# A change to a kernel

A Trainium2 kernel in raw Bass. Each change is traced through the code before it is run; then its result is given, and at the end why.

## The inputs

From the reference program:

~~~python
kernel_name = 'mk_macaron_d1_jaxref_r4_3b79d4'
_drawn_inputs = setup_inputs
def setup_inputs(seed: int=0):
    np.random.seed(seed)
    _w = jnp.asarray
    def _L0_attn_setup():
        import jax, jax.numpy as jnp
        import numpy as np
        from jax import lax
        B, T, HID, NH = (4, 512, 256, 16)
        D = HID // NH
        LN_EPS = 1e-05
        NORM_EPS = 1e-06
        key = jax.random.key(seed)
        ks = jax.random.split(key, 3)
        s = 0.02
        return {'x': jax.random.normal(ks[0], (B, T, HID), jnp.float32), 'ln_g': jnp.ones((HID,), jnp.float32), 'ln_b': jnp.zeros((HID,), jnp.float32), 'w_qkvb': jax.random.normal(ks[1], (HID, 4 * HID), jnp.float32) * s, 'b_qkvb': jnp.zeros((4 * HID,), jnp.float32), 'w_out': jax.random.normal(ks[2], (HID, HID), jnp.float32) * s, 'b_out': jnp.zeros((HID,), jnp.float32)}
    _L0_attn_in = _L0_attn_setup()
    def _L0_ffn_setup():
        import jax, jax.numpy as jnp
        import numpy as np
        D_IN, D_HID = (256, 1024)
        def _ternary(key, shape):
            return jax.random.randint(key, shape, -1, 2).astype(jnp.float32)
        def _tlin(x, w, s):
            return jnp.einsum('bsi,oi->bso', x, w) * s
        key = jax.random.key(seed)
        ks = jax.random.split(key, 12)
        inv = lambda fan: 1.0 / np.sqrt(fan).astype(np.float32)
        return {'x': jax.random.normal(ks[0], (4, 512, D_IN), dtype=jnp.float32), 'w1_w': _ternary(ks[1], (D_HID, D_IN)), 'w1_s': jax.random.uniform(ks[2], (D_HID,), dtype=jnp.float32) * inv(D_IN), 'w2_w': _ternary(ks[3], (D_HID, D_IN)), 'w2_s': jax.random.uniform(ks[4], (D_HID,), dtype=jnp.float32) * inv(D_IN), 'h1_w': _ternary(ks[5], (D_HID, D_HID)), 'h1_s': jax.random.uniform(ks[6], (D_HID,), dtype=jnp.float32) * inv(D_HID), 'h2_w': _ternary(ks[7], (D_HID, D_HID)), 'h2_s': jax.random.uniform(ks[8], (D_HID,), dtype=jnp.float32) * inv(D_HID), 'w3_w': _ternary(ks[9], (D_IN, D_HID)), 'w3_s': jax.random.uniform(ks[10], (D_IN,), dtype=jnp.float32) * inv(D_HID)}
    _L0_ffn_in = _L0_ffn_setup()
    _d = {'L0_attn_x': _L0_attn_in['x'], 'L0_attn_ln_g': _L0_attn_in['ln_g'], 'L0_attn_ln_b': _L0_attn_in['ln_b'], 'L0_attn_w_qkvb': _L0_attn_in['w_qkvb'], 'L0_attn_b_qkvb': _L0_attn_in['b_qkvb'], 'L0_attn_w_out': _L0_attn_in['w_out'], 'L0_attn_b_out': _L0_attn_in['b_out'], 'L0_ffn_w1_w': _L0_ffn_in['w1_w'], 'L0_ffn_w1_s': _L0_ffn_in['w1_s'], 'L0_ffn_w2_w': _L0_ffn_in['w2_w'], 'L0_ffn_w2_s': _L0_ffn_in['w2_s'], 'L0_ffn_h1_w': _L0_ffn_in['h1_w'], 'L0_ffn_h1_s': _L0_ffn_in['h1_s'], 'L0_ffn_h2_w': _L0_ffn_in['h2_w'], 'L0_ffn_h2_s': _L0_ffn_in['h2_s'], 'L0_ffn_w3_w': _L0_ffn_in['w3_w'], 'L0_ffn_w3_s': _L0_ffn_in['w3_s']}
    _x0 = _d['L0_attn_x']
    _d['L0_attn_x'] = jax.random.normal(jax.random.fold_in(jax.random.key(seed), 1), (4, 1024, 256), dtype=_x0.dtype)
    del _x0
    return _d
def setup_inputs(seed=0):
    import zlib
    import numpy as np
    out = dict(_drawn_inputs(seed))
    spreads = {'L0_attn_ln_g': (1.0, 0.2),
     'L0_attn_ln_b': (0.0, 0.1),
     'L0_attn_b_qkvb': (0.0, 0.1),
     'L0_attn_b_out': (0.0, 0.1)}
    factors = {}
    for name, (base, spread) in spreads.items():
        noise = np.random.default_rng([zlib.crc32(name.encode()), seed]).standard_normal(out[name].shape)
        drawn = base * np.exp(spread * noise) if base else spread * noise
        out[name] = jnp.asarray(drawn.astype(out[name].dtype))
    for name, factor in factors.items():
        out[name] = (out[name] * factor).astype(out[name].dtype)
    return out
~~~

## The kernel

This version passes the check below.

~~~python
from contextlib import ExitStack
import concourse.bass as bass
from concourse import mybir
F32 = mybir.dt.float32
F16 = mybir.dt.float16
ALU = mybir.AluOpType
ACT = mybir.ActivationFunctionType
AX = mybir.AxisListType
P = 128
B, T, HID = 4, 1024, 256
NH, D = 16, 16
FF = 1024
LN_EPS = 1e-5
NORM_EPS = 1e-6
KT_IN = HID // P
KT_FF = FF // P
SLAB_T = 128
SLABS = T // SLAB_T
N = B * SLAB_T
C = 16
CH = SLAB_T // C
HP = P // D
QUADS = P // 32
GB = KT_IN * B
GP = GB // 2
ITEMS = GP * CH
RUNS = 2 * ITEMS
COLS = KT_IN * N
HALVES = 2
HCH = CH // HALVES
HRUNS = RUNS // HALVES
RING = 4
PAR = {}
for _name, _n in (("w1_s", KT_FF), ("w2_s", KT_FF), ("h1_s", KT_FF), ("h2_s", KT_FF), ("w3_s", KT_IN),
                  ("ln_g", KT_IN), ("ln_b", KT_IN), ("b_qkvb", 4 * KT_IN), ("b_out", KT_IN)):
    PAR[_name] = (sum(n for _, n in PAR.values()), _n)
NPAR = sum(n for _, n in PAR.values())
W_AT = {}
for _name, _n in (("w1", KT_IN * FF), ("w2", KT_IN * FF), ("h1", KT_FF * FF), ("h2", KT_FF * FF), ("w3", KT_FF * HID)):
    W_AT[_name] = (sum(n for _, n in W_AT.values()), _n)
W_COLS = sum(n for _, n in W_AT.values())
W_PIECE = 2048
W_PIECES = W_COLS // W_PIECE
W_STAGES = 3
W_DONE = {name: -(-(at + n) // W_PIECE) for name, (at, n) in W_AT.items()}
KK = [(t, t) for t in range(1, C)]
QK = [(t, t + 1) for t in range(C)]
KK_AT = [HRUNS * t * (t - 1) // 2 for t in range(C + 1)]
DOTS = HALVES * (len(KK) + len(QK))
DOT_KK = [h * len(KK) for h in range(HALVES)]
DOT_QK = [HALVES * len(KK) + h * len(QK) for h in range(HALVES)]
SPLITS = DOT_QK[1] - DOT_KK[1]
PAIR_BUFFERS, HALF_BUFFERS = 4, 3
L1, L2, L3, LO = 0, 2 * KT_FF, 2 * KT_FF + 4 * KT_FF, 2 * KT_FF + 8 * KT_FF
SLOTS = LO + KT_FF
FFN_BANKS = 4
FFN_S, FFN_V = 4 * KT_FF, KT_IN
FFN_U = FFN_S + FFN_V
UNITS = 3 * KT_FF
ATT_BANKS = 2
PROJ = [2, 3, 0, 1, 6, 7, 4, 5]
ATT_USES = "SSSS" + "VV" + "SSSS" + "V" * DOTS + "VV"
U_PROJ = [0, 1, 2, 3, 6, 7, 8, 9]
U_NORM = 4
U_DOTS = 10
U_OUT = U_DOTS + DOTS
ATT_U = len(ATT_USES)
AV, AS = ATT_USES.count("V"), ATT_USES.count("S")
STEP_KNORM = 1
CHUNK_STEPS = 2 + 2 * (C - 1) + 1
ATT_STEPS = STEP_KNORM + CH * CHUNK_STEPS + 1
TICKS = 2 * SLOTS
ACT_LAG, POOL_LAG = 1, 2
E_PROJ = [2, 3, 4, 5, 8, 9, 10, 11]
E_NORM, E_KROOT = 7, 10
E_RETR = [14] + [30 + 16 * c for c in range(CH - 1)]
E_STATE = [E_RETR[0] + 14] + [e + 14 for e in E_RETR[1:]]
E_OUT = 158
LN_B = dict(sum=11, mean=12, square=15, sq_sum=16, var=21, root=27, apply=45, y_root=46, low=47)
LN_NEXT = dict(sum=50, mean=57, square=61, sq_sum=62, var=65, root=109, apply=125, y_root=126, low=127)
LN_ATT = dict(sum=129, mean=136, square=142, sq_sum=143, var=146, root=164, apply=168, y_root=172, low=174)
LN_ATT_FIRST = dict(sum=-18, mean=-15, square=-13, sq_sum=-11, var=-9, root=-4, apply=-2, y_root=4, low=8)
LN_LAST = dict(sum=0, mean=2, square=4, sq_sum=5, var=6, root=8, apply=13, low=13)
LN_SECOND = dict(sum=46, mean=48, square=50, sq_sum=51, var=54, root=60, apply=70, y_root=75, low=80)
QUARTERS = 4
SOLVE_B = {9: "offset", 10: 0, 11: 1, 12: 2, 13: 3}
BESIDE_B = {(1, "d"): "norm"}
BESIDE_NEXT = {(2, "d"): "center", (3, "d"): "offset", (3, "r"): 0, (4, "d"): 1, (4, "r"): 2, (5, "d"): 3, (6, "d"): "norm"}
BESIDE_ATT = {(7, "d"): "center"}
OUT_CHUNK, OUT_STEP = 4, 14
BOTH, ONE_FIRST, ONE_LAST = (TICKS, 0, 1, 1), (SLOTS, -18, 24, 18), (SLOTS, 0, 1, 14)
def ticks_of(slot, kind):
    slots, start, head_slots, head_ticks = kind
    def upto(x):
        if x <= head_slots:
            return start + x * head_ticks // head_slots
        rest = TICKS - start - head_ticks
        return start + head_ticks + (x - head_slots) * rest // (slots - head_slots)
    return range(upto(slot), upto(slot + 1))
def is_zero(v):
    return isinstance(v, int) and v == 0
def reads(who, j):
    return ATT_USES[:j + 1].count(who)
def dots_beside(c):
    if 1 <= c < HCH:
        return range(DOT_KK[1] + 5 * (c - 1), DOT_KK[1] + 5 * c)
    if c >= HCH:
        return range(DOT_QK[0] + 4 * (c - HCH), DOT_QK[0] + 4 * (c - HCH) + 4)
    return range(0)
TAKE_STEPS = range(5, C, 2)
PAIR_LEAD = {False: 4, True: 6}
HIGH_LEAD, LOW_LEAD = 4, 3
DOT_TICK = {DOT_KK[0] + i: E_RETR[0] + 3 + 2 * i // 3 for i in range(len(KK))}
for _c in range(CH):
    DOT_TICK.update({q: E_RETR[_c] + 3 + 3 * i // 2 for i, q in enumerate(dots_beside(_c))})
DOT_TICK.update({DOT_QK[1] + i: E_STATE[-1] + 2 + 4 * i // 5 for i in range(len(QK))})
def is_split(q):
    return DOT_KK[1] <= q < DOT_QK[1]
def dots_at(tick, split=None):
    return [q for q, e in DOT_TICK.items() if e == tick and split in (None, is_split(q))]
def dot(q):
    if q < DOT_QK[0]:
        h, j = divmod(q, len(KK))
        return (False, h) + KK[j]
    h, j = divmod(q - DOT_QK[0], len(QK))
    return (True, h) + QK[j]
def build(nc, x, w, wqkvb, wout, par, out):
    with ExitStack() as ctx:
        def sb(name, shape, dt=F32):
            return ctx.enter_context(nc.sbuf_tensor(name, shape, dt))
        def bank(name):
            return ctx.enter_context(nc.psum_tensor(name, [P, 512], F32))
        def sem(name):
            return ctx.enter_context(nc.semaphore(name))
        w_sb = sb("w_sb", [P, W_COLS], F16)
        wqkvb_sb = sb("wqkvb_sb", [P, KT_IN, 4 * HID])
        wout_sb = sb("wout_sb", [P, KT_IN, HID])
        par_sb = sb("par_sb", [P, NPAR])
        w3_half = sb("w3_half", [P, KT_IN])
        ln_gain = sb("ln_gain", [P, KT_IN])
        average = sb("average", [P, P])
        head_ones = sb("head_ones", [P, P])
        quad_ones = sb("quad_ones", [P, QUADS])
        head_minus = sb("head_minus", [P, P])
        head_ones16 = sb("head_ones16", [P, P], F16)
        head_minus16 = sb("head_minus16", [P, P], F16)
        side_ones = sb("side_ones", [P, 2])
        X = sb("X", [P, RING, KT_IN, N])
        xc = sb("xc", [P, KT_IN, N])
        xn = sb("xn", [P, KT_IN, N])
        roots = sb("roots", [P, 2, N])
        feature_sum = roots[:, 1, :]
        xn_hi = sb("xn_hi", [P, KT_IN, N], F16)
        xn_lo = sb("xn_lo", [P, KT_IN, N], F16)
        gate = sb("gate", [P, 2, N])
        hid = sb("hid", [P, 3, N])
        hid_hi = [sb(f"hid_hi{i}", [P, KT_FF, N], F16) for i in range(2)]
        hid_lo = [sb(f"hid_lo{i}", [P, KT_FF, N], F16) for i in range(2)]
        KQ = sb("KQ", [P, 2, COLS])
        V = sb("V", [P, COLS])
        beta = sb("beta", [P, COLS])
        U = sb("U", [P, COLS])
        O = sb("O", [P, COLS])
        k_sq = O
        O_in = sb("O_in", [P, COLS])
        k_raw = O_in
        NK = sb("NK", [P, HALVES, KK_AT[C]])
        stage = NK[:, :, :].rearrange("p h n -> p (h n)")
        pairs = sb("pairs", [P, PAIR_BUFFERS, N])
        pairs_hi = sb("pairs_hi", [P, HALF_BUFFERS, N], F16)
        pairs_lo = sb("pairs_lo", [P, HALF_BUFFERS, N], F16)
        qk_u = sb("qk_u", [P, N])
        KTr = sb("KTr", [P, 2, GP, 32])
        Kz = sb("Kz", [P, GP, P])
        UTr = sb("UTr", [P, GP, 32])
        Uz = sb("Uz", [P, GP, 2, 32])
        terms = sb("terms", [P, C, GB, C])
        resid = sb("resid", [P, GB, C])
        state = sb("state", [P, GB, 32])
        state_bd = sb("state_bd", [P, GB, P])
        ffn_bank = [bank(f"ffn_bank{i}") for i in range(FFN_BANKS)]
        ln_bank = bank("ln_bank")
        att_bank = [bank(f"att_bank{i}") for i in range(ATT_BANKS)]
        state_bank = bank("state_bank")
        retr_ps = state_bank[:, 0:GB * 2 * C]
        dstate_ps = state_bank[:, 256:512]
        x_loaded, par_loaded, att_w_loaded, w_staged, stored = (sem(n) for n in (
            "x_loaded", "par_loaded", "att_w_loaded", "w_staged", "stored"))
        masks_step, masks_ready, side_ready, consts_ready, state_zeroed, w_ready = (sem(n) for n in (
            "masks_step", "masks_ready", "side_ready", "consts_ready", "state_zeroed", "w_ready"))
        ln_summed, ln_filled, ln_read, ln_squared, ln_sq_summed, ln_inverted, ln_rooted, ln_normed = (sem(n) for n in (
            "ln_summed", "ln_filled", "ln_read", "ln_squared", "ln_sq_summed", "ln_inverted", "ln_rooted", "ln_normed"))
        ln_hi, ln_lo = sem("ln_hi"), sem("ln_lo")
        ffn_filled, ffn_read, ffn_added = sem("ffn_filled"), sem("ffn_read"), sem("ffn_added")
        hid_mixed, hid_hi_ready, hid_lo_ready = sem("hid_mixed"), sem("hid_hi_ready"), sem("hid_lo_ready")
        att_filled, att_read_v, att_read_s = sem("att_filled"), sem("att_read_v"), sem("att_read_s")
        att_offset, att_normed, k_rooted, y_inverted, y_rooted = (sem(n) for n in (
            "att_offset", "att_normed", "k_rooted", "y_inverted", "y_rooted"))
        y_scaled, y_added, k_ready, k_turned, pairs_made, pairs_hi_ready, pairs_ready, kz_ready = (sem(n) for n in (
            "y_scaled", "y_added", "k_ready", "k_turned", "pairs_made", "pairs_hi_ready", "pairs_ready", "kz_ready"))
        retr_ready, resid_ready, q_saved, u_turned, u_ready, dstate_ready, state_ready = (sem(n) for n in (
            "retr_ready", "resid_ready", "q_saved", "u_turned", "u_ready", "dstate_ready", "state_ready"))
        att_step, o_ready = sem("att_step"), sem("o_ready")
        def p(name, j):
            a = PAR[name][0] + j
            return par_sb[:, a:a + 1]
        def weight(name, k, m):
            at, n = W_AT[name]
            width = HID if name == "w3" else FF
            a = at + k * width + m * P
            return w_sb[:, a:a + P]
        def slab(s):
            return X[:, bass.ds(s % RING, 1), :, :].rearrange("p s k n -> p (s k) n")
        def both(ap):
            return ap.unsqueeze(1).to_broadcast([P, KT_IN, N])
        def half(ap, h):
            return ap.rearrange("p (g h r t) -> p g h r t", h=HALVES, r=2 * HCH, t=C)[:, :, h, :, :]
        def at_chunk(ap, c):
            return ap.rearrange("p (g c b t) -> p g c b t", c=CH, b=2, t=C)[:, :, c, :, :]
        def packed(ap, n):
            return ap.rearrange("p (g r w) -> p g r w", g=GP, w=n)
        def nk_row(t, c):
            row = NK[:, c // HCH, KK_AT[t]:KK_AT[t + 1]]
            return row.rearrange("p (g c b t) -> p g c b t", c=HCH, b=2, t=t)[:, :, c % HCH, :, :]
        def four(ap):
            return ap.rearrange("p (g b) t -> p g b t", b=2)
        def ffn_ps(off, j):
            return ffn_bank[(off + j) % FFN_BANKS][:, :]
        def pair(buf, q):
            w = dot(q)[3]
            return buf[:, q % buf.shape[1], 0:HRUNS * w]
        block = ctx.enter_context(nc.Block())
        FIRST, SECOND = (0, 0, 0), (1, 2, 1)
        LAST2, LAST = (2 * SLABS - 2, 0, SLABS - 2), (2 * SLABS - 1, 2, SLABS - 1)
        def calls_of(s):
            return (s * 2, 0, s + 1), (s * 2 + 1, 2, s - 1)
        def run(eng, alone, iteration, norm_only):
            second = (1, 1, "ffn1", 1, 0)
            alone(FIRST, (0, 0, "ffn1", 0, 0), second)
            iteration(0, ONE_FIRST, SECOND, None, ((2, 0, "att", None, 0), None, (3, 2, "ffn1", 2, 1), None))
            norm_only((4, 1, "att", None, 1))
            with eng.Fori(1, SLABS - 2) as s:
                a, b = calls_of(s)
                iteration(s, BOTH, a, b, (None, (s * 3 + 2, s - 1, "ffn2", b[0], s + 1), (s * 3 + 3, s + 2, "ffn1", s * 2 + 2, s + 1),
                                          (s * 3 + 4, s + 1, "att", None, s + 1)))
            s = SLABS - 2
            a, b = calls_of(s)
            iteration(s, BOTH, a, b, (None, (s * 3 + 2, s - 1, "ffn2", b[0], s + 1), None, (s * 3 + 3, s + 1, "att", None, s + 1)))
            iteration(s + 1, ONE_LAST, None, LAST2, (None, (s * 3 + 4, s, "ffn2", LAST2[0], s + 2), None, None))
            alone(LAST, (s * 3 + 5, s + 1, "ffn2", LAST[0], s + 2), None)
        def squares(job):
            ys = job[4]
            return gate if isinstance(ys, int) and ys == SLABS else xn
        def in_order(s, kind, a, b, jobs, attention, ln, ffn, lag=0):
            calls = [c for c in (a, b) if c]
            for slot in range(kind[0]):
                for tick in ticks_of(slot, kind):
                    for job, at in zip(jobs, (LN_ATT_FIRST, LN_B if a else LN_LAST, LN_NEXT, LN_ATT)):
                        if job:
                            for part in [p for p, e in at.items() if e == tick]:
                                ln(part, job)
                    attention(s, tick)
                k = slot - lag
                if k >= 0:
                    ffn(calls[k // SLOTS], k % SLOTS)
        def whole_norm(job, ln):
            for part in LN_SECOND:
                ln(part, job)
        def by_itself(call, job, second, ln, ffn, lag=0):
            whole_norm(job, ln)
            for k in range(SLOTS):
                if second:
                    for part in [p for p, e in LN_SECOND.items() if e == k]:
                        ln(part, second)
                if k >= lag:
                    ffn(call, k - lag)
        @block.sync
        def _(sp):
            def load(s, slot):
                sp.dma_start(X[:, bass.ds(slot, 1), :, :], x[:, bass.ds(s, 1), :, :]).then_inc(x_loaded, 16)
            def store(s, slot):
                sp.dma_start(out[:, bass.ds(s, 1), :, :], X[:, bass.ds(slot, 1), :, :]).then_inc(stored, 16)
            def stage_piece(i):
                if i >= W_STAGES:
                    sp.wait_ge(w_ready, i - W_STAGES + 1)
                a = i % W_STAGES * W_PIECE
                sp.dma_start(stage[:, a:a + W_PIECE], w[:, i * W_PIECE:(i + 1) * W_PIECE]).then_inc(w_staged, 16)
                sp.wait_ge(w_staged, 16 * (i + 1))
            sp.dma_start(par_sb[:, :], par).then_inc(par_loaded, 16)
            load(0, 0)
            sp.wait_ge(x_loaded, 16)
            for i in range(W_PIECES):
                stage_piece(i)
                if i == 2:
                    load(1, 1)
            sp.dma_start(wqkvb_sb[:, :, :], wqkvb).then_inc(att_w_loaded, 16)
            sp.dma_start(wout_sb[:, :, :], wout).then_inc(att_w_loaded, 16)
            for s in range(2, RING):
                sp.wait_ge(x_loaded, 16 * s)
                load(s, s)
            with sp.Fori(0, SLABS - RING) as s:
                sp.wait_ge(ffn_added, (s * 2 + 4) * FFN_V)
                store(s, s % RING)
                sp.wait_ge(stored, (s + 1) * 16)
                sp.wait_ge(x_loaded, s * 16 + 16 * RING)
                load(s + RING, s % RING)
            for s in range(SLABS - RING, SLABS):
                sp.wait_ge(ffn_added, ((2 * s + 3 if s < SLABS - 2 else SLABS + s) + 1) * FFN_V)
                store(s, s % RING)
            sp.wait_ge(stored, 16 * SLABS)
        @block.gpsimd
        def _(pool):
            pool.memset(average[:, :], 1.0 / HID).then_inc(masks_ready, 1)
            pool.memset(head_ones[:, :], 1.0).then_inc(masks_step, 1)
            pool.wait_ge(masks_step, 1)
            view = head_ones[:, :].rearrange("p (h i) -> p h i", i=D)
            pool.affine_select(out=view, in_=view, compare_op=ALU.is_ge, fill=0.0, base=0,
                               pattern=[[-D, HP], [0, D]], channel_multiplier=1).then_inc(masks_step, 1)
            pool.wait_ge(masks_step, 2)
            pool.affine_select(out=view, in_=view, compare_op=ALU.is_ge, fill=0.0, base=D - 1,
                               pattern=[[D, HP], [0, D]], channel_multiplier=-1).then_inc(masks_ready, 1)
            pool.memset(state[:, :, :], 0.0).then_inc(state_zeroed, 1)
            pool.memset(state_bd[:, :, :], 0.0).then_inc(state_ready, 1)
            pool.wait_ge(side_ready, 5)
            def ln(part, job):
                i, s, kind, n, _ = job
                if part == "sum":
                    if kind == "ffn1":
                        pool.wait_ge(x_loaded, s * 16 + 16)
                    elif kind == "ffn2":
                        pool.wait_ge(att_read_v, (s + 1) * AV)
                    else:
                        pool.wait_ge(ffn_added, (s + 1) * FFN_V if isinstance(s, int) and s < 2 else (s * 2 - 1) * FFN_V)
                    if not is_zero(i):
                        pool.wait_ge(ln_normed, i * 1)
                    pool.tensor_tensor(feature_sum.unsqueeze(1), slab(s)[:, 0:1, :], slab(s)[:, 1:2, :], ALU.add).then_inc(ln_summed, 1)
                if part == "sq_sum":
                    pool.wait_ge(ln_squared, i * 1 + 1)
                    sq = squares(job)
                    pool.tensor_tensor(feature_sum, sq[:, 0, :], sq[:, 1, :], ALU.add).then_inc(ln_sq_summed, 1)
                if part == "low" and kind != "att":
                    pool.wait_ge(ln_hi, n * 1 + 1)
                    pool.tensor_tensor(xn_lo[:, :, :], xn[:, :, :], xn_hi[:, :, :], ALU.subtract).then_inc(ln_lo, 1)
                if part == "low" and kind == "att":
                    pool.wait_ge(y_rooted, s * 1 + 1)
                    pool.tensor_tensor(xc[:, :, :], xc[:, :, :], both(roots[:, 0, :]), ALU.mult).then_inc(y_scaled, 1)
                    pool.wait_ge(y_scaled, s * 1 + 1)
                    resid = slab(s + RING)
                    pool.tensor_tensor(resid, resid, xc[:, :, :], ALU.add).then_inc(y_added, 1)
            def low(n, u):
                layer, m = divmod(u, KT_FF)
                pool.wait_ge(hid_hi_ready, n * UNITS + (u + 1))
                pool.tensor_tensor(hid_lo[layer % 2][:, m, :], hid[:, u % 3, :], hid_hi[layer % 2][:, m, :],
                                   ALU.subtract).then_inc(hid_lo_ready, 1)
            def ffn(call, k):
                n, _, _ = call
                if k < L2 and k % 2:
                    m = k // 2
                    pool.wait_ge(ffn_read, n * FFN_S + (2 * m + 2))
                    pool.tensor_tensor(hid[:, m % 3, :], hid[:, m % 3, :], gate[:, m % 2, :], ALU.mult).then_inc(hid_mixed, 1)
                    if m >= 1:
                        low(n, m - 1)
                elif k == L2:
                    low(n, KT_FF - 1)
                elif L2 <= k < LO and k % 8 == 7:
                    u = KT_FF + (k - L2) // 8 * 2
                    low(n, u)
                    low(n, u + 1)
            def make_pairs(s, q):
                of_q, h, t, w = dot(q)
                if q == 0:
                    pool.wait_ge(k_ready, s * KT_IN + KT_IN)
                if q >= PAIR_BUFFERS:
                    if is_split(q - PAIR_BUFFERS):
                        pool.wait_ge(pairs_ready, s * DOTS + (q - PAIR_BUFFERS + 1))
                    else:
                        pool.wait_ge(att_filled, s * ATT_U + (U_DOTS + q - PAIR_BUFFERS + 1))
                later = half(KQ[:, 1 if of_q else 0, :], h)[:, :, :, t:t + 1].to_broadcast([P, GP, 2 * HCH, w])
                pool.tensor_tensor(packed(pair(pairs, q), w), later, half(KQ[:, 0, :], h)[:, :, :, 0:w], ALU.mult).then_inc(pairs_made if is_split(q) else pairs_ready, 1)
            def low_pairs(s, q):
                pool.wait_ge(pairs_hi_ready, s * SPLITS + (q - DOT_KK[1] + 1))
                if is_split(q - HALF_BUFFERS):
                    pool.wait_ge(att_filled, s * ATT_U + (U_DOTS + q - HALF_BUFFERS + 1))
                pool.tensor_tensor(pair(pairs_lo, q), pair(pairs, q), pair(pairs_hi, q), ALU.subtract).then_inc(pairs_ready, 1)
            def make_kz(s, c):
                if c >= 1:
                    pool.wait_ge(dstate_ready, s * CH + c)
                pool.wait_ge(k_turned, s * CH + (c + 1))
                keys = KTr[:, c % 2, :, :].unsqueeze(2)
                pool.tensor_tensor(Kz[:, :, :].rearrange("p g (q w) -> p g q w", w=32),
                                   keys.to_broadcast([P, GP, QUADS, 32]),
                                   quad_ones[:, :].unsqueeze(1).unsqueeze(3).to_broadcast([P, GP, QUADS, 32]),
                                   ALU.mult).then_inc(kz_ready, 1)
            def attention(s, e):
                for q in dots_at(e + LOW_LEAD, True):
                    low_pairs(s, q)
                for split, lead in PAIR_LEAD.items():
                    for q in dots_at(e + lead, split):
                        make_pairs(s, q)
                for c in range(CH):
                    if e == E_RETR[c] + 3:
                        make_kz(s, c)
            def alone(call, job, second):
                by_itself(call, job, second, ln, ffn, POOL_LAG)
            def iteration(s, kind, a, b, jobs):
                in_order(s, kind, a, b, jobs, attention, ln, ffn, POOL_LAG)
            run(pool, alone, iteration, lambda job: whole_norm(job, ln))
        @block.scalar
        def _(act):
            act.wait_ge(par_loaded, 16)
            act.mul(w3_half[:, :], par_sb[:, PAR["w3_s"][0]:PAR["w3_s"][0] + KT_IN], 0.5).then_inc(consts_ready, 1)
            act.mul(ln_gain[:, :], par_sb[:, PAR["ln_g"][0]:PAR["ln_g"][0] + KT_IN],
                    (1.0 + LN_EPS) ** -0.5).then_inc(consts_ready, 1)
            act.wait_ge(consts_ready, 2)
            def ln(part, job):
                i, s, kind, _, _ = job
                if part == "square":
                    act.wait_ge(ln_read, i * 2 + 1)
                    sq = squares(job)
                    act.activation(sq[:, :, :], xc[:, :, :], ACT.Square).then_inc(ln_squared, 1)
                if part == "root":
                    act.wait_ge(ln_inverted, i * 1 + 1)
                    r = roots[:, 1 if kind == "att" else 0, :]
                    act.activation(r, r, ACT.Sqrt).then_inc(ln_rooted, 1)
                if part == "y_root" and kind == "att":
                    act.wait_ge(y_inverted, s * 1 + 1)
                    act.activation(roots[:, 0, :], roots[:, 0, :], ACT.Sqrt).then_inc(y_rooted, 1)
                if part == "apply":
                    act.wait_ge(ln_normed, i * 1 + 1)
                    if kind == "att":
                        for k in range(KT_IN):
                            act.activation(xn[:, k, :], xn[:, k, :], ACT.Identity, scale=ln_gain[:, k:k + 1],
                                           bias=p("ln_b", k)).then_inc(att_normed, 1)
                    else:
                        act.copy(xn_hi[:, :, :], xn[:, :, :]).then_inc(ln_hi, 1)
            def high(n, u):
                layer, m = divmod(u, KT_FF)
                if u < KT_FF:
                    act.wait_ge(hid_mixed, n * KT_FF + (u + 1))
                act.copy(hid_hi[layer % 2][:, m, :], hid[:, u % 3, :]).then_inc(hid_hi_ready, 1)
            def ffn(call, k):
                n, off, _ = call
                if k < L2:
                    m = k // 2
                    act.wait_ge(ffn_filled, n * FFN_U + (k + 1))
                    if k % 2 == 0:
                        if m >= 2:
                            act.wait_ge(hid_mixed, n * KT_FF + (m - 1))
                        act.activation(gate[:, m % 2, :], ffn_ps(off, k), ACT.Silu, scale=p("w1_s", m)).then_inc(ffn_read, 1)
                    else:
                        if m >= 3:
                            act.wait_ge(hid_lo_ready, n * UNITS + (m - 2))
                        act.activation(hid[:, m % 3, :], ffn_ps(off, k), ACT.Copy, scale=p("w2_s", m)).then_inc(ffn_read, 1)
                        if m >= 1:
                            high(n, m - 1)
                elif k == L2:
                    high(n, KT_FF - 1)
                elif L2 <= k < LO and k % 8 == 7:
                    u = KT_FF + (k - L2) // 8 * 2
                    for i in range(2):
                        j = KT_FF + u + i
                        layer, m = divmod(u + i, KT_FF)
                        act.wait_ge(ffn_filled, n * FFN_U + (j + 1))
                        act.wait_ge(hid_lo_ready, n * UNITS + (u + i - 2))
                        act.activation(hid[:, (u + i) % 3, :], ffn_ps(off, j), ACT.Gelu,
                                       scale=p(("h1_s", "h2_s")[layer - 1], m)).then_inc(ffn_read, 1)
                    for i in range(2):
                        act.wait_ge(ffn_read, n * FFN_S + (KT_FF + u + i + 1))
                        high(n, u + i)
            def project(s, i):
                j, use = PROJ[i], U_PROJ[i]
                which, g = divmod(j, KT_IN)
                cols = slice(g * N, (g + 1) * N)
                ps = att_bank[use % ATT_BANKS][:, :]
                dest = (KQ[:, 1, cols], k_raw[:, cols], V[:, cols], beta[:, cols])[which]
                act.wait_ge(att_filled, s * ATT_U + (use + 1))
                if which == 1:
                    act.activation(k_sq[:, cols], ps, ACT.Square, bias=p("b_qkvb", j))
                act.activation(dest, ps, ACT.Sigmoid if which == 3 else ACT.Identity, bias=p("b_qkvb", j)).then_inc(att_read_s, 1)
            def high_pairs(s, q):
                act.wait_ge(pairs_made, s * SPLITS + (q - DOT_KK[1] + 1))
                if is_split(q - HALF_BUFFERS):
                    act.wait_ge(att_filled, s * ATT_U + (U_DOTS + q - HALF_BUFFERS + 1))
                act.copy(pair(pairs_hi, q), pair(pairs, q)).then_inc(pairs_hi_ready, 1)
            def attention(s, e):
                for q in dots_at(e + HIGH_LEAD, True):
                    high_pairs(s, q)
                for i in range(len(PROJ)):
                    if e == E_PROJ[i] + 1:
                        project(s, i)
                if e == E_KROOT:
                    act.wait_ge(att_step, s * ATT_STEPS + STEP_KNORM)
                    act.activation(k_sq[:, :], k_sq[:, :], ACT.Sqrt).then_inc(k_rooted, 1)
                for c in range(CH):
                    if e == E_RETR[c] + 5:
                        act.wait_ge(resid_ready, s * CH + (c + 1))
                        act.copy(at_chunk(O[:, :], c), four(retr_ps.rearrange("p (g w) -> p g w", w=2 * C)[:, :, C:2 * C])).then_inc(q_saved, 1)
            def alone(call, job, second):
                by_itself(call, job, second, ln, ffn, ACT_LAG)
            def iteration(s, kind, a, b, jobs):
                in_order(s, kind, a, b, jobs, attention, ln, ffn, ACT_LAG)
            run(act, alone, iteration, lambda job: whole_norm(job, ln))
        @block.vector
        def _(dve):
            dve.wait_ge(masks_ready, 2)
            of_head = head_ones[:, :].rearrange("p (q b w) -> p q b w", b=2, w=D)[:, :, :, 0]
            nc.vector.tensor_reduce(quad_ones[:, :], of_head, AX.X, ALU.add).then_inc(side_ready, 1)
            nc.vector.tensor_reduce(side_ones[:, :], of_head.rearrange("p q b -> p b q"), AX.X, ALU.add).then_inc(side_ready, 1)
            nc.vector.tensor_scalar(head_minus[:, :], head_ones[:, :], -1.0, None, ALU.mult).then_inc(side_ready, 1)
            nc.vector.tensor_copy(head_ones16[:, :], head_ones[:, :]).then_inc(side_ready, 1)
            nc.vector.tensor_scalar(head_minus16[:, :], head_ones[:, :], -1.0, None, ALU.mult).then_inc(side_ready, 1)
            dve.wait_ge(consts_ready, 2)
            dve.wait_ge(state_zeroed, 1)
            dve.wait_ge(side_ready, 5)
            def convert(i):
                a = i % W_STAGES * W_PIECE
                dve.wait_ge(w_staged, 16 * (i + 1))
                nc.vector.tensor_copy(w_sb[:, i * W_PIECE:(i + 1) * W_PIECE], stage[:, a:a + W_PIECE]).then_inc(w_ready, 1)
            def ln_center(job):
                i, s, _, _, ys = job
                if not is_zero(ys):
                    dve.wait_ge(y_added, ys * 1)
                dve.wait_ge(ln_filled, i * 2 + 1)
                nc.vector.tensor_tensor(xc[:, :, :], slab(s), both(ln_bank[:, :]), ALU.subtract).then_inc(ln_read, 1)
            def ln_offset(job):
                i, s, kind, _, _ = job
                dve.wait_ge(ln_filled, i * 2 + 2)
                if kind == "att":
                    nc.vector.tensor_scalar(roots[:, 1, :], ln_bank[:, :], LN_EPS * LN_EPS / (1 + LN_EPS), None, ALU.add).then_inc(att_offset, 1)
                nc.vector.tensor_scalar(roots[:, 0, :], ln_bank[:, :], LN_EPS, None, ALU.add).then_inc(ln_read, 1)
            def ln_recip(job, quarter=None):
                i, s, kind, _, _ = job
                if not quarter:
                    if kind == "att":
                        dve.wait_ge(att_offset, s * 1 + 1)
                    else:
                        dve.wait_ge(ln_read, i * 2 + 2)
                r = roots[:, 1 if kind == "att" else 0, :]
                if quarter is not None:
                    r = r[:, quarter * N // QUARTERS:(quarter + 1) * N // QUARTERS]
                done = nc.vector.reciprocal(r, r)
                if quarter in (None, QUARTERS - 1):
                    done.then_inc(ln_inverted, 1)
            def ln_invert(job):
                ln_offset(job)
                ln_recip(job)
            def ln_part(job, part):
                if isinstance(part, str):
                    dict(center=ln_center, offset=ln_offset, invert=ln_invert, norm=ln_norm)[part](job)
                else:
                    ln_recip(job, part)
            def ln_norm(job):
                i, s, kind, _, ys = job
                dve.wait_ge(ln_rooted, i * 1 + 1)
                if not is_zero(ys):
                    dve.wait_ge(att_read_s, ys * AS)
                r = roots[:, 1 if kind == "att" else 0, :]
                nc.vector.tensor_tensor(xn[:, :, :], xc[:, :, :], both(r), ALU.mult).then_inc(ln_normed, 1)
                if kind == "att":
                    dve.wait_ge(ln_read, i * 2 + 2)
                    nc.vector.reciprocal(roots[:, 0, :], roots[:, 0, :]).then_inc(y_inverted, 1)
            def ffn_out(call):
                n, off, s = call
                xs = slab(s)
                for m in range(KT_IN):
                    j = FFN_S + m
                    dve.wait_ge(ffn_filled, n * FFN_U + (j + 1))
                    nc.vector.scalar_tensor_tensor(xs[:, m, :], ffn_ps(off, j), w3_half[:, m:m + 1],
                                                   xs[:, m, :], ALU.mult, ALU.add).then_inc(ffn_added, 1)
            def use(s, j):
                dve.wait_ge(att_filled, s * ATT_U + (j + 1))
                return att_bank[j % ATT_BANKS]
            def key_invert(s):
                for g in range(KT_IN):
                    ps = use(s, U_NORM + g)
                    nc.vector.tensor_scalar(k_sq[:, g * N:(g + 1) * N], ps[:, :], NORM_EPS * NORM_EPS, None, ALU.max).then_inc(att_read_v, 1)
                dve.wait_ge(att_read_v, s * AV + reads("V", U_NORM + 1))
                nc.vector.reciprocal(k_sq[:, :], k_sq[:, :]).then_inc(att_step, 1)
            def key_scale(s):
                dve.wait_ge(k_rooted, s * 1 + 1)
                for g in range(KT_IN):
                    cols = slice(g * N, (g + 1) * N)
                    nc.vector.tensor_tensor(KQ[:, 0, cols], k_raw[:, cols], k_sq[:, cols], ALU.mult).then_inc(k_ready, 1)
                dve.wait_ge(k_ready, s * KT_IN + KT_IN)
            def take_dots(s, q):
                of_q, h, t, w = dot(q)
                ps = packed(use(s, U_DOTS + q)[:, 0:HRUNS * w], w)
                if not of_q:
                    nc.vector.tensor_tensor(packed(NK[:, h, KK_AT[t]:KK_AT[t + 1]], w), ps,
                                            half(beta[:, :], h)[:, :, :, t:t + 1].to_broadcast([P, GP, 2 * HCH, w]),
                                            ALU.mult).then_inc(att_read_v, 1)
                    return
                buf = half(V[:, :], 0)[:, :, :, 0:w] if q % 2 else packed(qk_u[:, 0:HRUNS * w], w)
                nc.vector.tensor_tensor(buf, ps, half(U[:, :], h)[:, :, :, 0:w], ALU.mult).then_inc(att_read_v, 1)
                dve.wait_ge(att_read_v, s * AV + reads("V", U_DOTS + q))
                done = nc.vector.tensor_reduce(half(O_in[:, :], h)[:, :, :, t], buf, AX.X, ALU.add)
                if q == DOTS - 1:
                    done.then_inc(att_step, 1)
            def chunk(s, c, beside, call, job):
                count = [STEP_KNORM + c * CHUNK_STEPS]
                def step(ins):
                    count[0] += 1
                    ins.then_inc(att_step, 1)
                def last_step():
                    dve.wait_ge(att_step, s * ATT_STEPS + count[0])
                if c == HCH:
                    dve.wait_ge(att_read_v, s * AV + reads("V", U_DOTS + DOT_KK[c // HCH] + len(KK) - 1))
                if c == 0:
                    dve.wait_ge(att_read_s, s * AS + AS)
                    dve.wait_ge(y_added, s * 1 + 1)
                dots = list(dots_beside(c))
                if c >= 2:
                    dve.wait_ge(kz_ready, s * CH + (c - 1))
                nc.vector.transpose(KTr[:, c % 2, :, :], at_chunk(KQ[:, 0, :], c).rearrange("p g b t -> p g (b t)")).then_inc(k_turned, 1)
                dve.wait_ge(retr_ready, s * CH + (c + 1))
                retr = retr_ps.rearrange("p (g w) -> p g w", w=2 * C)[:, :, 0:C]
                nc.vector.tensor_tensor(four(resid[:, :, :]), at_chunk(V[:, :], c), four(retr), ALU.subtract).then_inc(resid_ready, 1)
                dve.wait_ge(resid_ready, s * CH + (c + 1))
                heads = terms[:, :, :, 0].rearrange("p t g -> p g t")
                step(nc.vector.tensor_tensor(four(heads), four(resid[:, :, :]), at_chunk(beta[:, :], c), ALU.mult))
                u = at_chunk(U[:, :], c)
                last_step()
                step(nc.vector.tensor_copy(u[:, :, :, 0], four(terms[:, 0, :, 0:1])[:, :, :, 0]))
                for t in range(1, C):
                    if c == 0:
                        take_dots(s, DOT_KK[0] + t - 1)
                        dve.wait_ge(att_read_v, s * AV + reads("V", U_DOTS + DOT_KK[0] + t - 1))
                    last_step()
                    step(nc.vector.tensor_tensor(four(terms[:, t, :, 1:t + 1]), nk_row(t, c), u[:, :, :, 0:t], ALU.mult))
                    last_step()
                    step(nc.vector.tensor_reduce(u[:, :, :, t], four(terms[:, t, :, 0:t + 1]), AX.X, ALU.add))
                    if job and t in SOLVE_B:
                        ln_part(job, SOLVE_B[t])
                    if call and t == OUT_STEP:
                        ffn_out(call)
                    if dots and t in TAKE_STEPS:
                        take_dots(s, dots.pop(0))
                last_step()
                nc.vector.transpose(UTr[:, :, :], u.rearrange("p g b t -> p g (b t)")).then_inc(u_turned, 1)
                dve.wait_ge(u_turned, s * CH + (c + 1))
                nc.vector.tensor_tensor(Uz[:, :, :, :], UTr[:, :, :].unsqueeze(2).to_broadcast([P, GP, 2, 32]),
                                        side_ones[:, :].unsqueeze(1).unsqueeze(3).to_broadcast([P, GP, 2, 32]),
                                        ALU.mult).then_inc(u_ready, 1)
                for q in dots:
                    take_dots(s, q)
                beside("d")
                dve.wait_ge(dstate_ready, s * CH + (c + 1))
                step(nc.vector.tensor_tensor(state[:, :, :], state[:, :, :], dstate_ps.rearrange("p (g w) -> p g w", w=32), ALU.add))
                last_step()
                nc.vector.tensor_tensor(state_bd[:, :, :].rearrange("p g (q w) -> p g q w", w=32),
                                        state[:, :, :].unsqueeze(2).to_broadcast([P, GB, QUADS, 32]),
                                        head_ones[:, :].rearrange("p (q w) -> p q w", w=32).unsqueeze(1).to_broadcast([P, GB, QUADS, 32]),
                                        ALU.mult).then_inc(state_ready, 1)
                beside("r")
            def att_out(s, att_job):
                for q in range(DOT_QK[1], DOTS):
                    take_dots(s, q)
                dve.wait_ge(att_step, (s + 1) * ATT_STEPS)
                dve.wait_ge(q_saved, s * CH + CH)
                nc.vector.tensor_tensor(O[:, :], O[:, :], O_in[:, :], ALU.add).then_inc(o_ready, 1)
                if att_job:
                    ln_invert(att_job)
                xs = slab(s)
                for m in range(KT_IN):
                    ps = use(s, U_OUT + m)
                    nc.vector.scalar_tensor_tensor(xs[:, m, :], ps[:, :], p("b_out", m), xs[:, m, :],
                                                   ALU.add, ALU.add).then_inc(att_read_v, 1)
                if att_job:
                    ln_norm(att_job)
            def alone(call, job, second):
                ln_center(job)
                ln_invert(job)
                ln_norm(job)
                if second:
                    for i in range(W_PIECES):
                        convert(i)
                    ln_center(second)
                    ln_invert(second)
                    ln_norm(second)
                ffn_out(call)
            def norm_only(job):
                ln_center(job)
                ln_invert(job)
                ln_norm(job)
            def iteration(s, kind, a, b, jobs):
                first_att, b_job, next_job, att_job = jobs
                if first_att:
                    norm_only(first_att)
                if not a:
                    ln_center(b_job)
                    ln_invert(b_job)
                key_invert(s)
                if not a:
                    ln_norm(b_job)
                key_scale(s)
                if a and b:
                    ln_center(b_job)
                dve.wait_ge(att_read_s, s * AS + 6)
                for c in range(CH):
                    def beside(gap, c=c):
                        for job, parts in ((b_job if a else None, BESIDE_B), (next_job, BESIDE_NEXT), (att_job, BESIDE_ATT)):
                            if job and (c, gap) in parts:
                                ln_part(job, parts[c, gap])
                    chunk(s, c, beside, a if c == OUT_CHUNK and b else None, b_job if c == 0 and a else None)
                att_out(s, att_job)
                ffn_out(b or a)
            run(dve, alone, iteration, norm_only)
        @block.tensor
        def _(pe):
            def ln(part, job):
                i = job[0]
                if part == "mean":
                    pe.wait_ge(ln_summed, i * 1 + 1)
                    if not is_zero(i):
                        pe.wait_ge(ln_read, i * 2)
                if part == "var":
                    pe.wait_ge(ln_sq_summed, i * 1 + 1)
                if part in ("mean", "var"):
                    nc.tensor.matmul(ln_bank[:, :], average[:, :], feature_sum, start=True, stop=True).then_inc(ln_filled, 1)
            def bank_free(call, j):
                n, _, _ = call
                i = j - FFN_BANKS
                if i >= 0:
                    pe.wait_ge(ffn_read, n * FFN_S + (i + 1))
                elif not is_zero(n):
                    if i + FFN_V >= 0:
                        pe.wait_ge(ffn_added, n * FFN_V + (i + 1))
                    else:
                        pe.wait_ge(ffn_read, n * FFN_S + (i + FFN_V + 1))
            def ffn(call, k, starting=False):
                n, off, _ = call
                def loaded(name):
                    if starting:
                        pe.wait_ge(w_ready, W_DONE[name])
                if k < L2:
                    m, up = divmod(k, 2)
                    if k == 0:
                        loaded("w2")
                        pe.wait_ge(ln_lo, n * 1 + 1)
                    bank_free(call, k)
                    name = "w2" if up else "w1"
                    for kk in range(KT_IN):
                        for part, v in enumerate((xn_hi, xn_lo)):
                            mm = nc.tensor.matmul(ffn_ps(off, k), weight(name, kk, m), v[:, kk, :],
                                                  start=kk == 0 and part == 0, stop=kk == KT_IN - 1 and part == 1)
                    mm.then_inc(ffn_filled, 1)
                    return
                layer, name = (0, "h1") if k < L3 else (1, "h2") if k < LO else (2, "w3")
                pair, kk = divmod(k - (L2, L3, LO)[layer], KT_FF)
                if kk == 0:
                    if pair == 0:
                        loaded(name)
                    for i in range(2):
                        bank_free(call, 2 * KT_FF + layer * KT_FF + 2 * pair + i)
                if pair == 0:
                    pe.wait_ge(hid_lo_ready, n * UNITS + (layer * KT_FF + kk + 1))
                for i in range(2):
                    j = 2 * KT_FF + layer * KT_FF + 2 * pair + i
                    for part, v in enumerate((hid_hi[layer % 2], hid_lo[layer % 2])):
                        mm = nc.tensor.matmul(ffn_ps(off, j), weight(name, kk, 2 * pair + i), v[:, kk, :],
                                              start=kk == 0 and part == 0, stop=kk == KT_FF - 1 and part == 1)
                    if kk == KT_FF - 1:
                        mm.then_inc(ffn_filled, 1)
            def att_use(s, j):
                i = j - ATT_BANKS
                if i >= 0:
                    if ATT_USES[i] == "V":
                        pe.wait_ge(att_read_v, s * AV + reads("V", i))
                    else:
                        pe.wait_ge(att_read_s, s * AS + reads("S", i))
                elif not is_zero(s):
                    pe.wait_ge(att_read_v, s * AV + (i + 1))
                return att_bank[j % ATT_BANKS]
            def project(s, i):
                ps, j = att_use(s, U_PROJ[i]), PROJ[i]
                for k in range(KT_IN):
                    mm = nc.tensor.matmul(ps[:, :], wqkvb_sb[:, k, j * P:(j + 1) * P], xn[:, k, :], start=k == 0, stop=k == KT_IN - 1)
                mm.then_inc(att_filled, 1)
            def dots(s, q):
                pe.wait_ge(pairs_ready, s * DOTS + (q + 1))
                ps, w = att_use(s, U_DOTS + q), HRUNS * dot(q)[3]
                if is_split(q):
                    ones = head_ones16 if dot(q)[0] else head_minus16
                    nc.tensor.matmul(ps[:, 0:w], ones[:, :], pair(pairs_hi, q), start=True, stop=False)
                    nc.tensor.matmul(ps[:, 0:w], ones[:, :], pair(pairs_lo, q), start=False, stop=True).then_inc(att_filled, 1)
                    return
                ones = head_ones if dot(q)[0] else head_minus
                nc.tensor.matmul(ps[:, 0:w], ones[:, :], pair(pairs, q), start=True, stop=True).then_inc(att_filled, 1)
            def retrieve(s, c):
                if c == 0:
                    pe.wait_ge(k_ready, s * KT_IN + KT_IN)
                pe.wait_ge(state_ready, s * CH + (c + 1))
                for g in range(GB):
                    cols = KQ[:, :, :].rearrange("p w (i n) -> p w i n", n=32)[:, :, (g // 2) * CH + c, (g % 2) * C:(g % 2 + 1) * C]
                    mm = nc.tensor.matmul(retr_ps[:, g * 2 * C:(g + 1) * 2 * C], state_bd[:, g, :], cols, start=True, stop=True)
                mm.then_inc(retr_ready, 1)
            def update(s, c):
                pe.wait_ge(kz_ready, s * CH + (c + 1))
                pe.wait_ge(u_ready, s * CH + (c + 1))
                pe.wait_ge(q_saved, s * CH + (c + 1))
                for g in range(GP):
                    mm = nc.tensor.matmul(dstate_ps[:, g * 64:(g + 1) * 64], Kz[:, g, :], Uz[:, g, :, :].rearrange("p b w -> p (b w)"), start=True, stop=True)
                mm.then_inc(dstate_ready, 1)
            def att_out(s):
                pe.wait_ge(o_ready, s * 1 + 1)
                for m in range(KT_IN):
                    ps = att_use(s, U_OUT + m)
                    for k in range(KT_IN):
                        mm = nc.tensor.matmul(ps[:, :], wout_sb[:, k, m * P:(m + 1) * P], O[:, k * N:(k + 1) * N], start=k == 0, stop=k == KT_IN - 1)
                    mm.then_inc(att_filled, 1)
            def attention(s, e):
                for i in range(len(PROJ)):
                    if e == E_PROJ[i]:
                        if i == 0:
                            pe.wait_ge(att_normed, s * KT_IN + KT_IN)
                        project(s, i)
                if e == E_NORM:
                    pe.wait_ge(att_read_s, s * AS + KT_IN)
                    for g in range(KT_IN):
                        ps = att_use(s, U_NORM + g)
                        nc.tensor.matmul(ps[:, :], head_ones[:, :], k_sq[:, g * N:(g + 1) * N], start=True, stop=True).then_inc(att_filled, 1)
                for c in range(CH):
                    if e == E_RETR[c]:
                        retrieve(s, c)
                    if e == E_STATE[c]:
                        update(s, c)
                for q in dots_at(e):
                    dots(s, q)
                if e == E_OUT:
                    att_out(s)
            def alone(call, job, second):
                by_itself(call, job, second, ln, lambda c, k: ffn(c, k, second is not None))
            def iteration(s, kind, a, b, jobs):
                if is_zero(s):
                    pe.wait_ge(att_w_loaded, 32)
                in_order(s, kind, a, b, jobs, attention, ln, ffn)
            pe.wait_ge(masks_ready, 2)
            pe.wait_ge(side_ready, 5)
            run(pe, alone, iteration, lambda job: whole_norm(job, ln))
def kernel(**inputs):
    import numpy as np
    import concourse.bacc as bacc
    from concourse.bass_utils import run_bass_kernel_spmd
    def of(name):
        return np.asarray(inputs["L0_" + name])
    def rows(a):
        return np.ascontiguousarray(a.reshape(-1, P, a.shape[-1]).transpose(1, 0, 2))
    x = of("attn_x").reshape(2, 2, SLABS, CH, C, KT_IN, P)
    x = np.ascontiguousarray(x.transpose(6, 2, 5, 0, 3, 1, 4)).reshape(P, SLABS, KT_IN, N)
    vectors = {"w1_s": "ffn_w1_s", "w2_s": "ffn_w2_s", "h1_s": "ffn_h1_s", "h2_s": "ffn_h2_s", "w3_s": "ffn_w3_s",
               "ln_g": "attn_ln_g", "ln_b": "attn_ln_b", "b_qkvb": "attn_b_qkvb", "b_out": "attn_b_out"}
    weights = {"w1": "ffn_w1_w", "w2": "ffn_w2_w", "h1": "ffn_h1_w", "h2": "ffn_h2_w", "w3": "ffn_w3_w"}
    arrays = {
        "x": x,
        "w": np.ascontiguousarray(np.concatenate([rows(of(weights[n]).T).reshape(P, -1) for n in W_AT], axis=1)),
        "wqkvb": rows(of("attn_w_qkvb")), "wout": rows(of("attn_w_out")),
        "par": np.ascontiguousarray(np.concatenate([of(vectors[n]).reshape(-1, P) for n in PAR]).T),
    }
    nc = bacc.Bacc("TRN2", target_bir_lowering=False, num_devices=1, dynamic_dma_scratch_size=1024)
    args = [nc.dram_tensor(f"in_{n}", list(a.shape), F32, kind="ExternalInput").ap() for n, a in arrays.items()]
    out = nc.dram_tensor("out", list(x.shape), F32, kind="ExternalOutput").ap()
    build(nc, *args, out)
    r = run_bass_kernel_spmd(nc, [{f"in_{n}": a for n, a in arrays.items()}], core_ids=[0])
    y = np.asarray(r.results[0]["out"]).reshape(P, SLABS, KT_IN, 2, CH, 2, C)
    return np.ascontiguousarray(y.transpose(3, 5, 1, 4, 6, 2, 0)).reshape(B, T, HID)
~~~

## The check

Each version is built for the chip and then run in the instruction-level simulator with its race detector on. The run must end, and the outputs must be finite and agree with the reference within bounds. A version can fail by a data race, a semaphore race, a deadlock, NaN or inf, wrong values, a read of memory that it has not written, or a refusal by the build. The simulator fills memory that was never written with NaN and refuses most reads of bytes that still belong to an earlier tile.

## Change 1, to the kernel above

~~~diff
--- before.py
+++ after.py
@@ -70,7 +70,7 @@
 CHUNK_STEPS = 2 + 2 * (C - 1) + 1
 ATT_STEPS = STEP_KNORM + CH * CHUNK_STEPS + 1
 TICKS = 2 * SLOTS
-ACT_LAG, POOL_LAG = 1, 2
+ACT_LAG, POOL_LAG = 2, 4
 E_PROJ = [2, 3, 4, 5, 8, 9, 10, 11]
 E_NORM, E_KROOT = 7, 10
 E_RETR = [14] + [30 + 16 * c for c in range(CH - 1)]
~~~

### Trace

1. The diff has one hunk: `ACT_LAG, POOL_LAG = 1, 2` becomes `2, 4`. The lags go to `in_order` and `by_itself` on the scalar and gpsimd queues. They shift where `ffn(call, k)` stands relative to `ln` parts and `attention`. No buffer, bank, semaphore count or shape is altered.

2. In `in_order`: `for slot in range(kind[0])`, `k = slot - lag`, `if k >= 0: ffn(calls[k // SLOTS], k % SLOTS)`. For BOTH, `kind[0]` is `TICKS` = 2*SLOTS; L1..LO: LO = 16+64 = 80, SLOTS = 88, so 176 slots. The last k is 175-lag: 173 on scalar, 171 on gpsimd, meaning slots 85 and 83 of the second call. Are dropped slots meaningful?

3. Scalar `ffn` acts for k < L2 (16), k == 16, and `L2 <= k < LO and k % 8 == 7`, last k = 79. Gpsimd acts at odd k < 16, k = 16, and the same k % 8 == 7, last 79. Slots 80..87 hold no work on either, so k up to 87-4 = 83 covers all. In `by_itself`, `for k in range(SLOTS)` with `if k >= lag` reaches 83 as well. No increment is lost, and totals per call are unchanged.

4. Gelu at k=79: u = 8 + 63//8*2 = 22, units 22 and 23, giving UNITS = 24. On the tensor queue the w3 layer begins at slot 80: `pe.wait_ge(hid_lo_ready, n * UNITS + (layer * KT_FF + kk + 1))` with layer 2. This wait is met by gpsimd work now issued in slot iteration 83 instead of 81. The question is whether something before that in the scalar or gpsimd queue waits on the tensor engine beyond its slot 80: a cycle.

5. Tensor has lag 0 with `ffn` after the ticks of its slot. It blocks at slot 80 (layer start) until gpsimd slot iteration 83. Likewise at slot 16 (`hid_lo_ready` unit 1..8): unit 7 comes from gpsimd k=16, iteration 20, scalar iteration 18. At slot 48 (h2, kk=0 needs unit 9): units 8,9 come from k=23, unit 15 from k=47, gpsimd iteration 51. Tensor at slot 55 waits unit 16, which gpsimd produced at iteration 51. At slot 48 tensor waits unit 9 only, at 54 waits unit 15.

6. So tensor at slot 16+kk needs gpsimd low(kk). low(m-1) is at k=2m+1, so low(0) at k=3, low(6) at k=15, low(7) at k=16. Tensor slot 23 needs iteration 20: free. Slot 16+6=22 needs iteration 19. low(kk) at iteration 2kk+7 against slot 16+kk: kk=6 gives 19<22. No stall ahead. Slot 48+kk needs u=8+kk: kk=6,7 need k=47, iteration 51 <= 54. Slots 80+kk need units 16+kk; units 22,23 at k=79, iteration 83, against slots 86,87. Gpsimd stays ahead in slot order everywhere.

7. The other direction: scalar k=79 waits `ffn_filled` of slot 79, now at iteration 81, later than before. Bank release: tensor slot k with 4 <= k < 16 calls `bank_free`, which waits on i=k-4, released by scalar at iteration k-4+2 = k-2: before slot k. With gate/hid chains: scalar k even, m>=2, waits `hid_mixed` m-1, meaning mix m-2 at gpsimd k'=2(m-2)+1=2m-3, iteration 2m+1. Scalar does that wait at k=2m, iteration 2m+2. Later, by one. Odd k=2m+1, m>=3 waits `hid_lo_ready` m-2, low(m-3) at k'=2(m-2)+1=2m-3, iteration 2m+1, scalar at iteration 2m+3. Fine. high(m-1) at k=2m+1, iteration 2m+3, waits hid_mixed m: mix m-1 at k'=2m-1, iteration 2m+3. Equal iteration; before, 2m+2 against 2m+1.

8. Equal iteration: does gpsimd's own iteration-(2m+3) ticks, before that mix, wait on scalar work after high(m-1)? Ticks precede `ffn` on both. Gpsimd's ticks wait on scalar ticks or earlier, or, through the tensor queue's `bank_free`, on scalar's `ffn_read` in that slot, which all precede scalar's `high` at that slot. So no cycle from same slot: gpsimd ticks need scalar ticks and reads, then gpsimd mix, then scalar high. At m=8, `high(n,7)` at k=16, iteration 18, needs mix 7 at k'=15, iteration 19. 

9. That inverts the old order: scalar iteration 18 is held until gpsimd finishes slots 18 and 19, so gpsimd must need no scalar tick of slot 19. In BOTH, tick = slot. `low_pairs` at tick e needs `high_pairs` at scalar tick e-1, so at slot 19 it needs tick 18, issued before the held `ffn`. In the first call, gpsimd tick 19 makes pairs for dots at tick 23, needing tensor dots to tick 21; tensor slots 16..20 need low units only to low(4), gpsimd iteration 15, and `bank_free` at slot 16 needs scalar's k=12 and k=13, iterations 14 and 15.

10. ONE_LAST has about 1.86 ticks per slot: slot 18 is ticks 45-46, slot 19 is 47-48. A low at tick 48 would need scalar tick 47, in held slot 19: a cycle. It needs a split dot at tick 51. Chunk 2 gives 49+3i//2 = 49, 50, 52, 53, 55: no 51. Tick 47 serves dot 50, needing scalar tick 46, which is issued. ONE_FIRST slot 18 is tick -5 and slot 19 tick -4; gpsimd has nothing needing scalar there.

11. Vector `ffn_out(call)` in chunk 4 at t=14 waits for tensor slot 87, which needs gpsimd iteration 83. Up to tick 83 gpsimd touches only chunk 4's dots (81..85), taken at t=5..11, and `make_kz` at 81, which needs `k_turned` from the chunk's start. No cycle.

12. Overwrites: in BOTH, `xn_hi` and `xn_lo` are rewritten at ticks 45-47 and 125-127, after both queues passed k=15 of the running call (gpsimd slot 19 or 107), so scalar's `ffn_filled` waits and gpsimd's `ffn_read` waits still precede them. `gate` and `hid` reuse stay on `hid_mixed` and `hid_lo_ready` waits.

13. Forecast: counts hold and data waits are intact. The riskiest point is scalar's `high(n, KT_FF - 1)` waiting on a mix one slot ahead in ONE_LAST; `DOT_TICK` leaving tick 51 empty closes it. A pass is expected.

Verdict before the run: it passes the check (chance of passing: 82 in 100).

### Result

The version passed the check.

## Why change 1 passed

A near version deadlocked:

~~~text
DeadlockException: Deadlock detected!
simulate(): machine quiescent with 18 timeline(s) still parked — deadlock:
  core 0 I-13277: parked on SemWait { wait: SyncWait { sync_type: semaphore, id: 141, ant_name: Some("pairs_ready"), wait_mode: sem_ge_imm, wait_value: Some(455), wait_reg: None }, receive_overhead_ns: 12 }
  core 0 I-135: parked on SemWait { wait: SyncWait { sync_type: semaphore, id: 123, ant_name: Some("ffn_added"), wait_mode: sem_ge_imm, wait_value: Some(30), wait_reg: None }, receive_overhead_ns: 0 }
[cut]
~~~

From that version to this one:

~~~diff
--- before.py
+++ after.py
@@ -71,5 +71,5 @@
 ATT_STEPS = STEP_KNORM + CH * CHUNK_STEPS + 1
 TICKS = 2 * SLOTS
-ACT_LAG, POOL_LAG = 1, 3
+ACT_LAG, POOL_LAG = 2, 4
 E_PROJ = [2, 3, 4, 5, 8, 9, 10, 11]
 E_NORM, E_KROOT = 7, 10
~~~

The rule comes from the code: each queue issues in program order, and `in_order` runs a slot's ticks before its `ffn`. The easiest place to break is slab 7, which runs as `ONE_LAST`.

Scalar's `high(n, KT_FF - 1)` at k = 16 waits on `hid_mixed` for mix 7, which gpsimd makes at k = 15. With lags 2 and 4, scalar is held in slot 18 until gpsimd's `ffn` in slot 19. By `ticks_of`, slot 18 is ticks 45-46 and slot 19 is ticks 47-48. Gpsimd's tick 47 runs `low_pairs` for dot tick 50, whose `high_pairs` is scalar's tick 46, already issued. Tick 48 would serve dot tick 51, and `E_RETR[_c] + 3 + 3 * i // 2` gives chunk 2 ticks 49, 50, 52, 53, 55.

With `ACT_LAG, POOL_LAG = 1, 3` the hold moves to scalar slot 17 and gpsimd slot 18. Gpsimd's tick 46 then needs dot 20 (tick 49) from `high_pairs` at scalar tick 45, in unreached slot 18: a cycle. The message agrees: 455 = 7 * 62 + 21, which is `dots` waiting for q = 20 in slab 7. The `ffn_added` wait for 30 is the store of slab 6, likely a consequence.

On a chip. No chip run of this version is shown, and a pass in the simulator leaves that open.

The trace in hindsight. The forecast was right. Steps 8 to 10 decided it: scalar's hold one slot early, then `ONE_LAST` with no split dot at tick 51.

Step 5 is false in its words "It blocks at slot 80 (layer start) until gpsimd slot iteration 83". Slot 80 (kk = 0) waits for count 17, unit 16, made at k = 55, iteration 59; only slots 86 and 87 need units 22 and 23 from iteration 83, as step 6 has it. Step 4's "now issued in slot iteration 83 instead of 81" likewise holds for those two slots alone. Step 5 also mixes counts with units: its "unit 9", "unit 15" and "unit 16" at slots 48, 54 and 55 are counts of `hid_lo_ready`, met by units 8, 14 and 15. Step 9's "inverts the old order" is loose: k = 16 and k' = 15 both stood at iteration 17 with lags 1 and 2.

The result settles the doubts over dropped slots and over reuse of `gate` and `hid`, for the simulator.

To carry over. When in-order queues are given different slot lags, find each wait whose producer now issues in a later slot than its consumer, and list what the producer's queue needs from the held queue in between. Do it for every slot-to-tick map, since a map with about two ticks per slot can deadlock where one tick per slot does not.
